# A change to a kernel

A Trainium2 kernel in Tile for eight cores. Each change is traced through the code before it is run; then its result is given, and at the end why.

## The inputs

From the reference program:

~~~python
kernel_name = 'mk_recurrent_d2_jaxref_r8_1ae5a8'
~~~

The reference program's inputs, by name, type and shape, before any split over the cores:

~~~text
L0_attn_x: bfloat16 [4, 1024, 256]
L0_attn_wq: bfloat16 [256, 256]
L0_attn_wk: bfloat16 [256, 256]
L0_attn_wv: bfloat16 [256, 256]
L0_attn_wo: bfloat16 [256, 256]
L0_ffn_w1: bfloat16 [704, 256]
L0_ffn_w2: bfloat16 [704, 256]
L0_ffn_w3: bfloat16 [256, 704]
L1_attn_W_attn: bfloat16 [256, 768]
L1_attn_b_attn: bfloat16 [768]
L1_attn_W_proj: bfloat16 [256, 256]
L1_attn_b_proj: bfloat16 [256]
L1_ffn_w_gate: bfloat16 [256, 1024]
L1_ffn_w_up: bfloat16 [256, 1024]
L1_ffn_w_down: bfloat16 [1024, 256]
~~~

## The kernel

This version passes the check below. Lines that stand in the diff are not repeated here, as marked.

~~~python
import numpy as np
import ml_dtypes
from concourse import bass, mybir
from concourse.libnrt import CoreAddress, logical_to_physical_core_id
from concourse.replica_groups import get_dma_mask_from_physical
AF = mybir.ActivationFunctionType
OP = mybir.AluOpType
AX = mybir.AxisListType
BF = mybir.dt.bfloat16
HF = mybir.dt.float16
F32 = mybir.dt.float32
I32 = mybir.dt.int32
ENG = mybir.EngineType
def input_shard_spec():
    return {}
def _peer(arm, rank):
    logical = arm.logical - arm.logical % 8 + rank
    phys = logical_to_physical_core_id(logical, arm.node_id_4)
    peer = CoreAddress.from_physical(phys)
    return peer.pnc, peer.rid, get_dma_mask_from_physical(arm.pa.phys, phys)
def kernel(tc, ins, outs):
    nc = tc.nc
    out = outs[0]
    with (
        tc.tile_pool(name="cst", bufs=1) as cst,
        tc.tile_pool(name="wk", bufs=2) as wk,
        tc.tile_pool(name="wk1", bufs=1) as wk1,
        tc.tile_pool(name="pp", bufs=4) as pp,
        tc.tile_pool(name="psS", bufs=2, space=bass.MemoryType.PSUM) as psS,
        tc.tile_pool(name="psO", bufs=2, space=bass.MemoryType.PSUM) as psO,
        tc.tile_pool(name="psM", bufs=2, space=bass.MemoryType.PSUM) as psM,
    ):
        K = _Kernel(tc, nc, ins, out, cst, wk, wk1, pp, psS, psO, psM)
        K.run()
class _Kernel:
    def __init__(self, tc, nc, ins, out, cst, wk, wk1, pp, psS, psO, psM):
        self.__dict__.update(locals())
    def T(self, shape, dt, name):
        return self.cst.tile(shape, dt, name=name)
    def misc(self, shape, dt=F32):
        return self.psM.tile(shape, dt, tag="m", name="m")
# ... lines 42 to 60 stand in the diff
        b = nc.sync.snap(pid // 2)
# ... lines 62 to 101 stand in the diff
            nc.vector.memset(t[64:128, 5, :], 0.0)
            src = ins["L0_ffn_" + nme]
            nc.sync.dma_start(out=t[:, 0:5, :], in_=src[0:640, :].rearrange("(o r) i -> r o i", r=128))
            nc.sync.dma_start(out=t[0:64, 5, :], in_=src[640:704, :])
            self.w12.append(t)
        self.w3 = T([128, 2, 704], BF, "r_w3")
        nc.sync.dma_start(out=self.w3[:], in_=ins["L0_ffn_w3"][:, :].rearrange("(o r) i -> r o i", r=128))
# ... lines 109 to 134 stand in the diff
        rs = self.wk.tile([128, n], F32, tag="rs" + tag, name="rs")
        for i, t in enumerate(tiles):
            nc.vector.bn_stats(st[:, i, :], t)
# ... lines 138 to 160 stand in the diff
        ps = self.misc([128, 512])
        nc.tensor.matmul(ps[:, 0:n], lhsT=self.ones32[:], rhs=sums[:], start=True, stop=True)
        g = self.T([128, n], F32, f"gam{n}")
        for i, c in enumerate(counts):
            nc.vector.tensor_scalar(
                out=g[:, i : i + 1], in0=ps[:, i : i + 1], scalar1=1.0 / c[0], scalar2=c[1], op0=OP.mult, op1=c[2]
            )
        th = self.T([128, 2, n], F32, f"th{n}")
        nc.vector.tensor_scalar(out=th[:, 0, :], in0=g[:], scalar1=0.5, scalar2=None, op0=OP.mult)
        nc.vector.tensor_scalar(out=th[:, 1, :], in0=g[:], scalar1=-0.5, scalar2=None, op0=OP.mult)
        return g, th
    def ternary(self, ap, th, i):
        nc, n = self.nc, ap.shape[1]
        a = self.wk1.tile([128, 1536], BF, tag="ta", name="ta")
        b = self.wk1.tile([128, 1536], BF, tag="tb", name="tb")
        nc.vector.tensor_scalar(out=a[:, :n], in0=ap, scalar1=th[:, 0, i : i + 1], scalar2=None, op0=OP.is_gt)
        nc.vector.tensor_scalar(out=b[:, :n], in0=ap, scalar1=th[:, 1, i : i + 1], scalar2=None, op0=OP.is_lt)
        nc.vector.tensor_tensor(out=ap, in0=a[:, :n], in1=b[:, :n], op=OP.subtract)
    def prep_l0_attn(self):
# ... lines 180 to 239 stand in the diff
                f = 3 * h + i
                n = min(128, 704 - 128 * f)
                for o in range(2):
                    nc.tensor.transpose(ps[0:n, i, 128 * o : 128 * o + 128], self.w3[:, o, 128 * f : 128 * f + n], self.ident[:])
            if h == 0:
                nc.vector.tensor_copy(self.w3T[:, 0:3, :], ps[:])
            else:
                nc.vector.tensor_copy(self.w3T[:, 3:5, :], ps[:, 0:2, :])
# ... lines 248 to 451 stand in the diff
                )
            kv = k[:].rearrange("p (a b) n -> p a b n", b=2)
            hi = self.wk1.tile([128, 2, 256], F32, tag="hi", name="hi")
            lo = self.wk1.tile([128, 2, 256], F32, tag="lo", name="lo")
            nc.vector.tensor_tensor(out=hi[:], in0=kv[:, :, 0, :], in1=kv[:, :, 1, :], op=OP.max)
            nc.vector.tensor_tensor(out=lo[:], in0=kv[:, :, 0, :], in1=kv[:, :, 1, :], op=OP.min)
            th = self.wk1.tile([128, 2, 256], F32, tag="thr", name="thr")
# ... lines 459 to 467 stand in the diff
                hf, j = divmod(i, 4)
# ... lines 469 to 517 stand in the diff
        for arm in self.tc.SwitchCoreId(engines=[ENG.Pool], n=128):
            me = arm.logical % 8
            if me != 0:
                pnc, rid, mask = _peer(arm, 0)
                cc.remote_dma(self.recv[ch][:, me, :, :], self.fo[ch][:], remote_sem=sem, pid=pnc, routing_id=rid, dma_engine_mask=mask)
# ... lines 523 to 530 stand in the diff
        ov = self.out[:, :, :].rearrange("b (t k q r) d -> k b q r t d", k=2, q=2, r=64)
        for r in range(8):
            src = self.fo[ch] if r == 0 else self.recv[ch][:, r, :, :]
            for k in range(2):
# ... lines 535 to 594 stand in the diff
~~~

## The check

Each version is built for the chip and then run in the instruction-level simulator with its race detector on. The run must end, and the outputs must be finite and agree with the reference within bounds. A version can fail by a data race, a semaphore race, a deadlock, NaN or inf, wrong values, a read of memory that it has not written, or a refusal by the build. The simulator fills memory that was never written with NaN and refuses most reads of bytes that still belong to an earlier tile. Tile gives a tile its slot at its first write; tiles of one tag take their slots in the order in which the code first writes them, while other ready work may be reordered; a deadlock over slots is found when the kernel is built.

## Change 1, to the kernel above

~~~diff
--- before.py
+++ after.py
@@ -42,19 +42,35 @@
     def run(self):
         nc, tc, T = self.nc, self.tc, self.T
         self.load_inputs()
-        self.oth1 = [T([128, 2, 256], HF, f"oth1_{c}") for c in range(2)]
+        self.XK = [[T([128, 2, 4, 2, 64], HF, f"xk{L}{c}") for c in range(2)] for L in range(2)]
+        self.xs = [T([128, 2, 4, 64], HF, f"xs{c}") for c in range(2)]
+        self.xr = [T([128, 2, 4, 64], HF, f"xr{c}") for c in range(2)]
         self.recv = [T([128, 8, 2, 256], BF, f"recv{c}") for c in range(2)]
-        for c in range(2):
-            nc.gpsimd.memset(self.recv[c][:], 0.0)
         with tc.collective(
             replica_groups=[list(range(8))],
-            shared_outs=[t[:] for t in (*self.oth1, *self.recv)],
+            shared_outs=[self.xr[c][:] for c in range(2)] + [t[:] for t in self.recv],
             sems=4,
         ) as cc:
             self.cc = cc
             self.body()
+    def const(self, a, dt, name):
+        t = self.T(list(a.shape), dt, name)
+        return t, self.nc.inline_tensor(a, name="c_" + name)
     def load_inputs(self):
         nc, T, ins = self.nc, self.T, self.ins
+        bfd = ml_dtypes.bfloat16
+        self.wa = {}
+        for nme in ("wq", "wk", "wv", "wo"):
+            t = T([128, 2, 256], BF, "r_" + nme)
+            nc.scalar.dma_start(out=t[:], in_=ins["L0_attn_" + nme][:, :].rearrange("(o r) i -> r o i", r=128))
+            self.wa[nme] = t
+        self.ident, d = self.const(np.eye(128, dtype=bfd), BF, "ident")
+        nc.gpsimd.dma_start(out=self.ident[:], in_=d[:, :])
+        self.identh, d = self.const(np.eye(128, dtype=np.float16), HF, "identh")
+        nc.gpsimd.dma_start(out=self.identh[:], in_=d[:, :])
+        hm = (np.arange(128)[:, None] // 16 == np.arange(8)[None, :]).astype(np.float32)
+        self.hmask, d = self.const(hm, F32, "hmask")
+        nc.gpsimd.dma_start(out=self.hmask[:], in_=d[:, :])
         pid = nc.sync.partition_id()
         p = nc.sync.snap(pid % 2)
         q = nc.sync.snap(1 - p)
@@ -62,40 +78,20 @@
         xv = ins["L0_attn_x"][:, :, :].rearrange("b (t k q r) d -> k b q r t d", k=2, q=2, r=64)
         self.xo = T([128, 4, 256], BF, "xo")
         self.xt = T([128, 4, 256], BF, "xt")
-        for k in range(2):
-            nc.sync.dma_start(
-                out=self.xo[64 * k : 64 * k + 64, :, :],
-                in_=xv[k][bass.ds(b, 1), bass.ds(p, 1)].rearrange("b q r t d -> (b q r) t d"),
-            )
-        for k in range(2):
-            nc.sync.dma_start(
-                out=self.xt[64 * k : 64 * k + 64, :, :],
-                in_=xv[k][bass.ds(b, 1), bass.ds(q, 1)].rearrange("b q r t d -> (b q r) t d"),
-            )
-        ident = nc.inline_tensor(np.eye(128, dtype=ml_dtypes.bfloat16), name="c_ident")
+        for dst, who in ((self.xo, p), (self.xt, q)):
+            for k in range(2):
+                nc.sync.dma_start(
+                    out=dst[64 * k : 64 * k + 64, :, :],
+                    in_=xv[k][bass.ds(b, 1), bass.ds(who, 1)].rearrange("b q r t d -> (b q r) t d"),
+                )
         m = np.zeros((2, 128, 64), np.float32)
         tri = np.arange(64)[:, None] <= np.arange(64)[None, :]
         m[:, :64] = tri
         m[1, 64:] = 1.0
-        masks = nc.inline_tensor(m.astype(ml_dtypes.bfloat16), name="c_masks")
-        s = np.zeros((128, 4), np.float32)
-        for c in range(4):
-            s[32 * c + 16, c] = 1.0
-        sel = nc.inline_tensor(s.astype(ml_dtypes.bfloat16), name="c_sel")
-        self.ident = T([128, 128], BF, "ident")
-        self.identh = T([128, 128], HF, "identh")
+        m = ((m - 1.0) * 1e30).astype(bfd)
+        masks = nc.inline_tensor(m, name="c_masks")
         self.mask = T([128, 64], BF, "mask")
-        self.sel = T([128, 4], BF, "sel")
-        nc.scalar.dma_start(out=self.ident[:], in_=ident[:, :])
-        identh = nc.inline_tensor(np.eye(128, dtype=np.float16), name="c_identh")
-        nc.scalar.dma_start(out=self.identh[:], in_=identh[:, :])
-        self.wa = {}
-        for nme in ("wq", "wk", "wv", "wo"):
-            t = T([128, 2, 256], BF, "r_" + nme)
-            nc.scalar.dma_start(out=t[:], in_=ins["L0_attn_" + nme][:, :].rearrange("(o r) i -> r o i", r=128))
-            self.wa[nme] = t
         nc.sync.dma_start(out=self.mask[:], in_=masks[bass.ds(p, 1), :, :].rearrange("o k j -> (o k) j"))
-        nc.sync.dma_start(out=self.sel[:], in_=sel[:, :])
         self.w12 = []
         for nme in ("w1", "w2"):
             t = T([128, 6, 256], BF, "r_" + nme)
@@ -109,26 +105,25 @@
         W = ins["L1_attn_W_attn"]
         self.wattn = T([128, 2, 768], BF, "wattn")
         nc.sync.dma_start(out=self.wattn[:], in_=W[:, :].rearrange("(c r) o -> r c o", r=128))
-        self.bq1 = T([128, 2, 2], BF, "bq1")
-        self.wp = T([128, 4, 256], BF, "wp")
-        nc.vector.memset(self.wp[:], 0.0)
-        wpv = ins["L1_attn_W_proj"][:, :].rearrange("(g c d) o -> c d g o", g=4, c=4)
-        for c in range(4):
-            nc.sync.dma_start(out=self.wp[32 * c : 32 * c + 16, :, :], in_=wpv[c])
         self.wpn = T([128, 2, 256], BF, "wpn")
         nc.sync.dma_start(out=self.wpn[:], in_=ins["L1_attn_W_proj"][:, :].rearrange("(c r) o -> r c o", r=128))
         self.bias = T([128, 6], BF, "bias")
         with nc.allow_non_contiguous_dma(reason="bias column"):
             nc.sync.dma_start(out=self.bias[:], in_=ins["L1_attn_b_attn"][:].rearrange("(c r) -> r c", r=128))
-        self.bp = T([1, 256], BF, "bp")
-        nc.sync.dma_start(out=self.bp[:], in_=ins["L1_attn_b_proj"][:].rearrange("(o r) -> o r", o=1))
+        self.bp = T([128, 256], BF, "bp")
+        nc.sync.dma_start(out=self.bp[:], in_=ins["L1_attn_b_proj"][:].rearrange("(o r) -> o r", o=1).to_broadcast([128, 256]))
         self.wg = T([128, 2, 1024], BF, "wg")
         self.wu = T([128, 2, 1024], BF, "wu")
         nc.sync.dma_start(out=self.wg[:], in_=ins["L1_ffn_w_gate"][:, :].rearrange("(c r) o -> r c o", r=128))
         nc.sync.dma_start(out=self.wu[:], in_=ins["L1_ffn_w_up"][:, :].rearrange("(c r) o -> r c o", r=128))
         self.wd = T([128, 2, 4, 256], BF, "wd")
         nc.sync.dma_start(out=self.wd[:], in_=ins["L1_ffn_w_down"][:, :].rearrange("(f g j) o -> g f j o", f=2, j=4))
-    def layernorm(self, tiles, outs, tag):
+    def copy(self, eng, dst, src):
+        if eng == "s":
+            self.nc.scalar.activation(dst, src, AF.Identity)
+        else:
+            self.nc.vector.tensor_copy(dst, src)
+    def layernorm(self, tiles, outs, tag, act=False):
         nc, n = self.nc, len(tiles)
         st = self.wk.tile([128, n, 6], F32, tag="st" + tag, name="st")
         mv = self.wk.tile([128, n, 2], F32, tag="mv" + tag, name="mv")
@@ -138,23 +133,31 @@
             nc.vector.bn_aggr(mv[:, i, :], st[:, i, :])
         nc.vector.tensor_scalar(out=rs[:], in0=mv[:, :, 1], scalar1=1e-5, scalar2=None, op0=OP.add)
         nc.gpsimd.tensor_tensor(out=rs[:], in0=rs[:], in1=self.mhalf[:, 0:n], op=OP.pow)
+        if act:
+            nb = self.wk.tile([128, n], F32, tag="nb" + tag, name="nb")
+            nc.vector.scalar_tensor_tensor(out=nb[:], in0=mv[:, :, 0], scalar=-1.0, in1=rs[:], op0=OP.mult, op1=OP.mult)
         for i, t in enumerate(tiles):
-            nc.vector.tensor_scalar(
-                out=outs[i], in0=t, scalar1=mv[:, i, 0:1], scalar2=rs[:, i : i + 1], op0=OP.subtract, op1=OP.mult
-            )
-    def transpose_tok(self, src, dst):
-        nc = self.nc
-        ps = self.misc([128, 2, 256], HF)
+            if act and i % 2:
+                nc.scalar.activation(outs[i], t, AF.Identity, bias=nb[:, i : i + 1], scale=rs[:, i : i + 1])
+            else:
+                nc.vector.tensor_scalar(
+                    out=outs[i], in0=t, scalar1=mv[:, i, 0:1], scalar2=rs[:, i : i + 1], op0=OP.subtract, op1=OP.mult
+                )
+    def transpose_tok(self, src, dst, eng):
+        nc = self.nc
+        ps = self.misc([128, 2, 4, 64], HF)
         for i in range(2):
             for c in range(2):
-                nc.tensor.transpose(ps[:, c, 128 * i : 128 * i + 128], src[i][:, 128 * c : 128 * c + 128], self.identh[:])
-        nc.vector.tensor_copy(dst, ps[:])
+                nc.tensor.transpose(
+                    ps[:, c, 2 * i : 2 * i + 2, :].rearrange("p k r -> p (k r)"), src[i][:, 128 * c : 128 * c + 128], self.identh[:]
+                )
+        self.copy(eng, dst, ps[:])
     def absmean(self, tiles, counts):
         nc, n = self.nc, len(tiles)
         sums = self.wk.tile([128, n], F32, tag=f"as{n}", name="as")
         for i, (ap, use_act) in enumerate(tiles):
             if use_act:
-                junk = self.wk1.tile([128, 1536], BF, tag="junk", name="junk")
+                junk = self.wk1.tile([128, 1536], BF, tag="ta", name="junk")
                 nc.scalar.activation(junk[:, : ap.shape[1]], ap, AF.Abs, accum_out=sums[:, i : i + 1])
             else:
                 nc.vector.tensor_reduce(out=sums[:, i : i + 1], in_=ap, axis=AX.X, op=OP.add, apply_absolute_value=True)
@@ -180,60 +183,38 @@
         nc, T = self.nc, self.T
         fl = lambda t: t[:].rearrange("p a b -> p (a b)")
         cnt = (65536.0, 1e-5, OP.max)
-        self.gam_a, th = self.absmean([(fl(self.wa[k]), i % 2 == 1) for i, k in enumerate(("wq", "wk", "wv", "wo"))], [cnt] * 4)
+        names = ("wq", "wk", "wv", "wo")
+        self.gam_a, th = self.absmean([(fl(self.wa[k]), i % 2 == 1) for i, k in enumerate(names)], [cnt] * 4)
         self.gqk = T([128, 1], F32, "gqk")
         nc.vector.tensor_tensor(out=self.gqk[:], in0=self.gam_a[:, 0:1], in1=self.gam_a[:, 1:2], op=OP.mult)
         self.go4 = T([128, 1], F32, "go4")
         nc.vector.tensor_scalar(out=self.go4[:], in0=self.gam_a[:, 3:4], scalar1=0.25, scalar2=None, op0=OP.mult)
-        for i, k in enumerate(("wq", "wk", "wv", "wo")):
+        self.wT = {}
+        for i, k in enumerate(names):
             self.ternary(fl(self.wa[k]), th, i)
-        self.wkT = T([128, 2, 256], BF, "wkT")
-        self.wvT = T([128, 2, 256], BF, "wvT")
-        for k, dst in (("wq", None), ("wk", self.wkT), ("wv", self.wvT)):
+            dst = T([128, 2, 256], BF, k + "T")
             ps = self.misc([128, 2, 256], BF)
             for c in range(2):
                 for o in range(2):
                     nc.tensor.transpose(ps[:, c, 128 * o : 128 * o + 128], self.wa[k][:, o, 128 * c : 128 * c + 128], self.ident[:])
-            if dst is not None:
-                nc.vector.tensor_copy(dst[:], ps[:])
-            else:
-                for c in range(2):
-                    for e in range(2):
-                        nc.vector.tensor_copy(
-                            self.wqe[0][:, c, e, :, e, :],
-                            ps[:, c, :].rearrange("p (a e d) -> p a e d", e=2, d=16)[:, :, e, :],
-                        )
-        wop = T([128, 2, 16, 32], BF, "wop")
-        nc.gpsimd.memset(wop[:], 0.0)
-        nc.gpsimd.tensor_copy(wop[:, :, :, 0:16], self.wa["wo"][:].rearrange("p o (h d) -> p o h d", d=16))
-        self.woT = T([128, 4, 256], BF, "woT")
-        for g2 in range(2):
-            ps = self.misc([128, 2, 256], BF)
-            for i in range(2):
-                g = 2 * g2 + i
-                for o in range(2):
-                    nc.tensor.transpose(
-                        ps[:, i, 128 * o : 128 * o + 128],
-                        wop[:, o, 4 * g : 4 * g + 4, :].rearrange("p h d -> p (h d)"),
-                        self.ident[:],
-                    )
-            nc.vector.tensor_copy(self.woT[:, 2 * g2 : 2 * g2 + 2, :], ps[:])
+            self.copy("s" if i < 3 else "v", dst[:], ps[:])
+            self.wT[k] = dst
     def prep_l0_ffn(self):
         nc, T = self.nc, self.T
         fl = lambda t: t[:].rearrange("p a b -> p (a b)")
         cnt = (704.0 * 256.0, 1e-8, OP.add)
         _, th = self.absmean([(fl(self.w12[0]), True), (fl(self.w12[1]), True), (fl(self.w3), True)], [cnt] * 3)
-        self.ternary(fl(self.w12[0]), th, 0)
-        self.ternary(fl(self.w12[1]), th, 1)
-        self.ternary(fl(self.w3), th, 2)
         self.w12T = [T([128, 2, 768], BF, f"w{k}T") for k in (1, 2)]
         for k in range(2):
+            self.ternary(fl(self.w12[k]), th, k)
             for c in range(2):
                 ps = self.misc([128, 768], BF)
                 for o in range(6):
                     nc.tensor.transpose(ps[:, 128 * o : 128 * o + 128], self.w12[k][:, o, 128 * c : 128 * c + 128], self.ident[:])
                 nc.vector.tensor_copy(self.w12T[k][:, c, :], ps[:])
+        self.ternary(fl(self.w3), th, 2)
         self.w3T = T([128, 6, 256], BF, "w3T")
+        nc.gpsimd.memset(self.w3T[64:128, 5, :], 0.0)
         for h in range(2):
             ps = self.misc([128, 3, 256], BF)
             for i in range(3):
@@ -248,204 +229,194 @@
                 nc.vector.tensor_copy(self.w3T[0:64, 5, :], ps[0:64, 2, :])
     def prep_l1(self):
         nc, T = self.nc, self.T
+        self.b1 = T([128, 6], F32, "b1")
+        nc.gpsimd.tensor_copy(self.b1[:], self.bias[:])
+        bvb = T([128, 2, 128], BF, "bvb")
         for c in range(2):
-            for e in range(2):
-                nc.gpsimd.tensor_copy(
-                    self.wqe[1][:, c, e, :, e, :],
-                    self.wattn[:, c, 0:256].rearrange("p (a e d) -> p a e d", e=2, d=16)[:, :, e, :],
+            nc.gpsimd.tensor_copy(bvb[:, c, :], self.bias[:, 4 + c : 5 + c].to_broadcast([128, 128]))
+        ps = self.misc([128, 256])
+        for c in range(2):
+            nc.tensor.matmul(ps[:], lhsT=bvb[:, c, :], rhs=self.wpn[:, c, :], start=c == 0, stop=c == 1)
+        self.bb4 = T([128, 256], F32, "bb4")
+        nc.vector.tensor_tensor(out=self.bb4[:], in0=ps[:], in1=self.bp[:], op=OP.add)
+        nc.vector.tensor_scalar(out=self.bb4[:], in0=self.bb4[:], scalar1=0.25, scalar2=None, op0=OP.mult)
+    def w_of(self, L, k):
+        if L == 0:
+            return self.wT[("wq", "wk", "wv")[k]][:]
+        return self.wattn[:, :, 256 * k : 256 * k + 256]
+    def proj_q(self, L, ch):
+        nc = self.nc
+        w, x = self.w_of(L, 0), self.XK[L][ch]
+        ps = self.misc([128, 2, 256])
+        for hp in range(2):
+            for c in range(2):
+                nc.tensor.matmul(ps[:, hp, :], lhsT=w[:, c, 128 * hp : 128 * hp + 128], rhs=x[:, c, :, 0, :], start=c == 0, stop=c == 1)
+        qs = self.wk.tile([128, 2, 256], HF, tag="qs", name="qs")
+        if L == 0:
+            nc.vector.tensor_scalar(out=qs[:], in0=ps[:], scalar1=self.gqk[:], scalar2=None, op0=OP.mult)
+        else:
+            for hp in range(2):
+                nc.vector.tensor_scalar(out=qs[:, hp, :], in0=ps[:, hp, :], scalar1=self.b1[:, hp : hp + 1], scalar2=None, op0=OP.add)
+        qp = [self.wk1.tile([128, 8, 256], HF, tag=f"qp{ch}{hp}", name="qp") for hp in range(2)]
+        for hp in range(2):
+            for h in range(8):
+                nc.vector.tensor_scalar(out=qp[hp][:, h, :], in0=qs[:, hp, :], scalar1=self.hmask[:, h : h + 1], scalar2=None, op0=OP.mult)
+        self.QP[L][ch] = qp
+    def proj_k(self, L, ch, eng):
+        nc = self.nc
+        w, x = self.w_of(L, 1), self.XK[L][ch]
+        for hp in range(2):
+            ps = self.misc([128, 512])
+            for c in range(2):
+                nc.tensor.matmul(
+                    ps[:], lhsT=w[:, c, 128 * hp : 128 * hp + 128], rhs=x[:, c, :, :, :].rearrange("p k s r -> p (k s r)"),
+                    start=c == 0, stop=c == 1,
                 )
-        self.b1 = T([128, 6], F32, "b1")
-        nc.vector.tensor_copy(self.b1[:], self.bias[:])
-        self.bqe = T([128, 2, 2], F32, "bqe")
-        for hp in range(2):
-            for e in range(2):
-                nc.vector.tensor_tensor(
-                    out=self.bqe[:, hp, e : e + 1], in0=self.b1[:, hp : hp + 1], in1=self.par[:, e : e + 1], op=OP.mult
-                )
-        ps = self.misc([128, 512])
-        for c in range(2):
-            nc.tensor.matmul(ps[0:1, 0:256], lhsT=self.bias[:, 4 + c : 5 + c], rhs=self.wpn[:, c, :], start=c == 0, stop=c == 1)
-        bb = T([1, 256], BF, "bb")
-        nc.vector.tensor_tensor(out=bb[:], in0=ps[0:1, 0:256], in1=self.bp[:], op=OP.add)
-        nc.sync.dma_start(out=self.wp[16:17, 0, :], in_=bb[:])
-    def proj_q(self, L, xo, ch):
-        nc = self.nc
-        for hp in range(2):
-            ps = self.misc([128, 2, 256])
-            for e in range(2):
-                for c in range(2):
-                    w = self.wqe[L][:, c, e, 4 * hp : 4 * hp + 4, :, :].rearrange("p a e d -> p (a e d)")
-                    nc.tensor.matmul(ps[:, e, :], lhsT=w, rhs=xo[:, c, :], start=c == 0, stop=c == 1)
-            dst = self.QT[L][:, hp, :, 256 * ch : 256 * ch + 256]
+            dst = self.KT[L][:, hp, 512 * ch : 512 * ch + 512]
             if L == 0:
-                nc.vector.tensor_scalar(out=dst, in0=ps[:], scalar1=self.gqk[:], scalar2=None, op0=OP.mult)
+                self.copy(eng, dst, ps[:])
+            elif eng == "s":
+                nc.scalar.activation(dst, ps[:], AF.Identity, bias=self.b1[:, 2 + hp : 3 + hp])
             else:
-                for e in range(2):
-                    nc.vector.tensor_scalar(out=dst[:, e, :], in0=ps[:, e, :], scalar1=self.bqe[:, hp, e : e + 1], scalar2=None, op0=OP.add)
-    def proj_k(self, L, xo, xt, ch):
-        nc = self.nc
-        for hp in range(2):
-            ps = self.misc([128, 2, 256])
-            for s, x in enumerate((xo, xt)):
-                for c in range(2):
-                    if L == 0:
-                        w = self.wkT[:, c, 128 * hp : 128 * hp + 128]
-                    else:
-                        w = self.wattn[:, c, 256 + 128 * hp : 384 + 128 * hp]
-                    nc.tensor.matmul(ps[:, s, :], lhsT=w, rhs=x[:, c, :], start=c == 0, stop=c == 1)
-            src = ps[:].rearrange("p s (k r) -> p k s r", r=64)
-            dst = self.KT[L][:, hp, 4 * ch : 4 * ch + 4, :, :]
-            if L == 0:
-                nc.vector.tensor_copy(dst, src)
-            else:
-                nc.vector.tensor_scalar(out=dst, in0=src, scalar1=self.b1[:, 2 + hp : 3 + hp], scalar2=None, op0=OP.add)
-    def proj_v(self, L, xo, xt, ch):
-        nc = self.nc
+                nc.vector.tensor_scalar(out=dst, in0=ps[:], scalar1=self.b1[:, 2 + hp : 3 + hp], scalar2=None, op0=OP.add)
+    def proj_v(self, L, ch, eng):
+        nc = self.nc
+        w, x = self.w_of(L, 2), self.XK[L][ch]
         for k2 in range(2):
             ps = self.misc([128, 2, 256])
             for i in range(2):
                 k = 2 * k2 + i
-                for s, x in enumerate((xo, xt)):
-                    for c in range(2):
-                        w = self.wvT[:, c, :] if L == 0 else self.wattn[:, c, 512:768]
-                        nc.tensor.matmul(
-                            ps[64 * s : 64 * s + 64, i, :], lhsT=x[:, c, 64 * k : 64 * k + 64], rhs=w, start=c == 0, stop=c == 1
-                        )
+                for c in range(2):
+                    nc.tensor.matmul(
+                        ps[:, i, :], lhsT=x[:, c, k, :, :].rearrange("p s r -> p (s r)"), rhs=w[:, c, :], start=c == 0, stop=c == 1
+                    )
             kb = 4 * ch + 2 * k2
             dst = self.VA[L][:, kb : kb + 2, :, 0:16]
             src = ps[:].rearrange("p i (h d) -> p i h d", d=16)
             if L == 0:
-                nc.vector.tensor_scalar(out=dst, in0=src, scalar1=self.gam_a[:, 2:3], scalar2=None, op0=OP.mult)
+                if eng == "s":
+                    nc.scalar.activation(dst, src, AF.Identity, scale=self.gam_a[:, 2:3])
+                else:
+                    nc.vector.tensor_scalar(out=dst, in0=src, scalar1=self.gam_a[:, 2:3], scalar2=None, op0=OP.mult)
             else:
-                nc.vector.tensor_copy(dst, src)
-    def attention(self, L, ch):
+                self.copy(eng, dst, src)
+    def attention(self, L, ch, hp):
         nc = self.nc
         if ch == 0:
-            units = [[(0, 0, 256, True)], [(1, 64, 192, True)], [(2, 128, 128, True), (3, 192, 64, True)]]
+            units = [[(0, 0, 256, 0)]]
         else:
-            units = [[(k, 0, 256, k == 4)] for k in range(5)]
-            units += [[(5, 64, 192, True)], [(6, 128, 128, True), (7, 192, 64, True)]]
-        last = units[-1][-1][0]
-        obs = []
-        for g in range(4):
-            hp, s2 = divmod(g, 2)
-            o = self.psO.tile([128, 256], F32, tag="o", name="o")
+            units = [[(k, 0, 256, 0)] for k in range(5)]
+        b = 4 * ch
+        units += [[(b + 1, 64, 192, 64)], [(b + 2, 128, 128, 128), (b + 3, 192, 64, 64)]]
+        last = [4 * ch + 1, 4 * ch + 3]
+        o = self.psO.tile([128, 2, 8, 17], F32, tag="o", name="o")
+        first = True
+        for g in range(2):
             for u in units:
-                s = self.psS.tile([128, 2, 512], F32, tag="s", name="s")
-                pt = self.pp.tile([128, 2, 512], BF, tag="p", name="p")
-                w = sum(x[2] for x in u)
-                off = 0
-                for kb, q0, n, _ in u:
-                    for e in range(2):
-                        for r in range(2):
-                            a = 32 * (2 * s2 + r)
+                s = self.psS.tile([128, 4, 256], F32, tag="s", name="s")
+                c0 = u[-1][3]
+                if c0:
+                    pt = self.PD[self.pd_i % len(self.PD)]
+                    self.pd_i += 1
+                else:
+                    pt = self.pp.tile([128, 4, 256], BF, tag="p", name="p")
+                for kb, q0, n, col in u:
+                    diag = kb >= 4 * ch
+                    for h in range(4):
+                        nc.tensor.matmul(
+                            s[:, h, col : col + n],
+                            lhsT=self.KT[L][:, hp, 128 * kb : 128 * kb + 128],
+                            rhs=self.QP[L][ch][hp][:, 4 * g + h, q0 : q0 + n],
+                            start=h % 2 == 0 and kb == u[0][0],
+                            stop=h % 2 == 1 and not diag,
+                        )
+                    if diag:
+                        for h2 in range(2):
                             nc.tensor.matmul(
-                                s[:, r, 2 * off + e * n : 2 * off + e * n + n],
-                                lhsT=self.KT[L][a : a + 32, hp, kb, :, :].rearrange("p s r -> p (s r)"),
-                                rhs=self.QT[L][a : a + 32, hp, e, 256 * ch + q0 : 256 * ch + q0 + n],
-                                start=True,
-                                stop=True,
+                                s[:, 2 * h2 : 2 * h2 + 2, col : col + 64],
+                                lhsT=self.ident[:],
+                                rhs=self.mask[:].unsqueeze(1).to_broadcast([128, 2, 64]),
+                                start=False,
+                                stop=kb == u[-1][0],
                             )
-                    off += n
-                nc.scalar.activation(pt[:, :, 0 : 2 * w], s[:, :, 0 : 2 * w], AF.Exp, scale=0.25)
-                off = 0
-                for kb, q0, n, diag in u:
-                    pv = pt[:, :, 2 * off : 2 * off + 2 * n].rearrange("p r (e n) -> p r e n", e=2)
-                    if diag:
-                        for r in range(2):
-                            blk = pv[:, r, :, 0:64]
-                            nc.gpsimd.tensor_tensor(
-                                out=blk, in0=blk, in1=self.mask[:].unsqueeze(1).to_broadcast([128, 2, 64]), op=OP.mult
+                nc.scalar.activation(pt[:, :, c0:256], s[:, :, c0:256], AF.Exp, scale=0.25)
+                for kb, q0, n, col in u:
+                    for tt in range(2):
+                        if q0 >= 128 * (tt + 1):
+                            continue
+                        a = col - q0 + 128 * tt if n >= 128 else 0
+                        for h in range(4):
+                            nc.tensor.matmul(
+                                o[:, tt, 4 * g + h, :],
+                                lhsT=pt[:, h, a : a + 128],
+                                rhs=self.VA[L][:, kb, 8 * hp + 4 * g + h, 0:17],
+                                start=first,
+                                stop=kb == last[1] and g == 1 and h == 3,
                             )
-                    for c in range(4):
-                        nc.tensor.matmul(
-                            o[32 * c : 32 * c + 32, q0 : q0 + n],
-                            lhsT=self.VA[L][:, kb, 4 * g + c, :],
-                            rhs=pv[:, c // 2, c % 2, :],
-                            start=kb == 0,
-                            stop=kb == last,
-                        )
-                    off += n
-            ob = self.wk.tile([128, 256], BF, tag=f"ob{g}", name="ob")
-            nc.vector.tensor_copy(ob[:], o[:])
-            obs.append(ob)
-        return obs
-    def finish(self, obs, wo, emit):
-        nc = self.nc
-        sm = self.misc([128, 2, 16])
-        for g in range(4):
-            for tt in range(2):
-                nc.tensor.matmul(
-                    sm[:, tt, 4 * g : 4 * g + 4], lhsT=obs[g][:, 128 * tt : 128 * tt + 128], rhs=self.sel[:], start=True, stop=True
-                )
-        rec = self.wk.tile([128, 2, 16], F32, tag="rec", name="rec")
-        nc.vector.reciprocal(rec[:], sm[:])
-        rb = self.wk1.tile([128, 2, 16, 32], BF, tag="rb", name="rb")
-        nc.vector.tensor_copy(rb[:], rec[:].unsqueeze(3).to_broadcast([128, 2, 16, 32]))
-        ons = []
-        for g in range(4):
-            r = self.misc([128, 256])
-            for tt in range(2):
-                nc.tensor.matmul(
-                    r[:, 128 * tt : 128 * tt + 128],
-                    lhsT=rb[:, tt, 4 * g : 4 * g + 4, :].rearrange("p h d -> p (h d)"),
-                    rhs=self.ident[:],
-                    start=True,
-                    stop=True,
-                )
-            on = self.wk.tile([128, 256], BF, tag=f"on{g}", name="on")
-            nc.vector.tensor_tensor(out=on[:], in0=obs[g][:], in1=r[:], op=OP.mult)
-            ons.append(on)
+                            first = False
+        idx = (2 * L + ch) * 2 + hp
+        nc.vector.tensor_copy(self.SM[:, idx, :, :], o[:, :, :, 16])
+        rec = self.wk.tile([128, 2, 8], F32, tag="rec", name="rec")
+        nc.vector.reciprocal(rec[:], self.SM[:, idx, :, :])
+        on = self.wk.tile([128, 2, 8, 16], BF, tag="on", name="on")
+        nc.vector.tensor_tensor(
+            out=on[:], in0=o[:, :, :, 0:16], in1=rec[:].unsqueeze(3).to_broadcast([128, 2, 8, 16]), op=OP.mult
+        )
+        ps = self.misc([128, 2, 128], BF)
         for tt in range(2):
-            y = self.misc([128, 256])
-            for g in range(4):
-                nc.tensor.matmul(y[:], lhsT=ons[g][:, 128 * tt : 128 * tt + 128], rhs=wo[:, g, :], start=g == 0, stop=g == 3)
-            emit(tt, y)
+            nc.tensor.transpose(ps[:, tt, :], on[:, tt, :, :].rearrange("p h d -> p (h d)"), self.ident[:])
+        ot = self.wk.tile([128, 2, 128], BF, tag=f"ot{hp}", name="ot")
+        nc.vector.tensor_copy(ot[:], ps[:])
+        return ot
+    def project(self, ots, w, emit):
+        nc = self.nc
+        y = self.misc([128, 2, 256])
+        for tt in range(2):
+            for c in range(2):
+                nc.tensor.matmul(y[:, tt, :], lhsT=ots[c][:, tt, :], rhs=w[:, c, :], start=c == 0, stop=c == 1)
+            emit(tt, y[:, tt, :])
     def gate(self, dst, ps):
         nc = self.nc
         t = self.wk.tile([128, 256], F32, tag="gt", name="gt")
         nc.scalar.activation(t[:], ps, AF.Tanh, scale=0.25)
         nc.vector.scalar_tensor_tensor(out=dst, in0=t[:], scalar=1.0, in1=ps, op0=OP.add, op1=OP.mult)
-    def ffn0(self, xo, ch):
-        nc = self.nc
+    def ffn0(self, ch):
+        nc = self.nc
+        x = self.XK[0][ch]
         h = self.wk.tile([128, 6, 256], BF, tag="h0", name="h0")
         for f in range(6):
-            n = min(128, 704 - 128 * f)
             ps = self.misc([128, 2, 256])
             for k in range(2):
                 for c in range(2):
                     nc.tensor.matmul(
-                        ps[0:n, k, :], lhsT=self.w12T[k][:, c, 128 * f : 128 * f + n], rhs=xo[:, c, :], start=c == 0, stop=c == 1
+                        ps[:, k, :], lhsT=self.w12T[k][:, c, 128 * f : 128 * f + 128], rhs=x[:, c, :, 0, :], start=c == 0, stop=c == 1
                     )
             t = self.wk.tile([128, 256], F32, tag="t0", name="t0")
-            nc.scalar.activation(t[0:n, :], ps[0:n, 0, :], AF.Tanh, scale=0.5)
-            nc.vector.scalar_tensor_tensor(out=h[0:n, f, :], in0=t[0:n, :], scalar=1.0, in1=ps[0:n, 1, :], op0=OP.add, op1=OP.mult)
+            nc.scalar.activation(t[:], ps[:, 0, :], AF.Tanh, scale=0.5)
+            nc.vector.scalar_tensor_tensor(out=h[:, f, :], in0=t[:], scalar=1.0, in1=ps[:, 1, :], op0=OP.add, op1=OP.mult)
         for tt in range(2):
             ps = self.misc([128, 256])
             for f in range(6):
-                n = min(128, 704 - 128 * f)
-                nc.tensor.matmul(
-                    ps[:], lhsT=h[0:n, f, 128 * tt : 128 * tt + 128], rhs=self.w3T[0:n, f, :], start=f == 0, stop=f == 5
-                )
+                nc.tensor.matmul(ps[:], lhsT=h[:, f, 128 * tt : 128 * tt + 128], rhs=self.w3T[:, f, :], start=f == 0, stop=f == 5)
             self.gate(self.gu[0][:, 2 * ch + tt, :], ps[:])
-    def ffn1(self, xo, ch):
-        nc = self.nc
+    def ffn1(self, ch):
+        nc = self.nc
+        x = self.XK[1][ch]
         hs = self.wk.tile([128, 2, 4, 256], BF, tag="hs", name="hs")
         for hf in range(2):
             h = self.wk.tile([128, 4, 256], F32, tag="h1", name="h1")
+            k = self.wk1.tile([128, 4, 256], F32, tag="k1", name="k1")
             for j in range(4):
                 ps = self.misc([128, 2, 256])
-                for k, w in enumerate((self.wg, self.wu)):
+                for kk, w in enumerate((self.wg, self.wu)):
                     for c in range(2):
                         wv = w[:, c, 512 * hf : 512 * hf + 512].rearrange("p (g j) -> p j g", j=4)[:, j, :]
-                        nc.tensor.matmul(ps[:, k, :], lhsT=wv, rhs=xo[:, c, :], start=c == 0, stop=c == 1)
+                        nc.tensor.matmul(ps[:, kk, :], lhsT=wv, rhs=x[:, c, :, 0, :], start=c == 0, stop=c == 1)
                 t = self.wk.tile([128, 256], F32, tag="t1", name="t1")
                 nc.scalar.activation(t[:], ps[:, 0, :], AF.Tanh, scale=0.5)
                 a = self.wk.tile([128, 256], F32, tag="a1", name="a1")
                 nc.vector.scalar_tensor_tensor(out=a[:], in0=t[:], scalar=1.0, in1=ps[:, 0, :], op0=OP.add, op1=OP.mult)
                 nc.vector.tensor_tensor(out=h[:, j, :], in0=a[:], in1=ps[:, 1, :], op=OP.mult)
-            k = self.wk1.tile([128, 4, 256], F32, tag="k1", name="k1")
-            for j in range(4):
                 nc.vector.tensor_scalar(
                     out=k[:, j, :].bitcast(I32), in0=h[:, j, :].bitcast(I32), scalar1=0x7FFFFFFC, scalar2=3 - j,
                     op0=OP.bitwise_and, op1=OP.bitwise_or,
@@ -459,9 +430,9 @@
             nc.vector.tensor_tensor(out=th[:, 0, :], in0=hi[:, 0, :], in1=hi[:, 1, :], op=OP.min)
             nc.vector.tensor_tensor(out=th[:, 1, :], in0=lo[:, 0, :], in1=lo[:, 1, :], op=OP.max)
             nc.vector.tensor_tensor(out=th[:, 0, :], in0=th[:, 0, :], in1=th[:, 1, :], op=OP.max)
-            m = self.wk1.tile([128, 4, 256], BF, tag="m1", name="m1")
-            nc.vector.tensor_tensor(out=m[:], in0=k[:], in1=th[:, 0:1, :].to_broadcast([128, 4, 256]), op=OP.is_ge)
-            nc.vector.tensor_tensor(out=hs[:, hf, :, :], in0=h[:], in1=m[:], op=OP.mult)
+            nc.vector.tensor_tensor(out=k[:], in0=k[:], in1=th[:, 0:1, :].to_broadcast([128, 4, 256]), op=OP.is_ge)
+            for j in range(4):
+                nc.gpsimd.tensor_tensor(out=hs[:, hf, j, :], in0=h[:, j, :], in1=k[:, j, :], op=OP.mult)
         for tt in range(2):
             ps = self.misc([128, 256])
             for i in range(8):
@@ -469,49 +440,40 @@
                 nc.tensor.matmul(
                     ps[:], lhsT=hs[:, hf, j, 128 * tt : 128 * tt + 128], rhs=self.wd[:, hf, j, :], start=i == 0, stop=i == 7
                 )
-            self.gate(self.gu[1][:, 2 * ch + tt, :], ps[:])
+            t = 2 * ch + tt
+            self.gate(self.gu[1][:, t, :], ps[:])
+            b = self.wk.tile([128, 256], F32, tag="bg", name="bg")
+            nc.gpsimd.tensor_tensor(out=b[:], in0=self.gu[1][:, t, :], in1=self.bb4[:], op=OP.mult)
+            nc.gpsimd.tensor_tensor(out=self.x1[:, t, :], in0=self.x1[:, t, :], in1=b[:], op=OP.add)
     def consts(self):
         nc, T = self.nc, self.T
         self.mhalf = T([128, 8], F32, "mhalf")
         nc.gpsimd.memset(self.mhalf[:], -0.5)
         self.ones32 = T([128, 128], F32, "ones32")
         nc.gpsimd.memset(self.ones32[:], 1.0)
-        self.wqe, self.QT, self.KT, self.VA, self.gu = [], [], [], [], []
+        self.QP, self.KT, self.VA, self.gu = [[None] * 2, [None] * 2], [], [], []
         for L in range(2):
-            w = T([128, 2, 2, 8, 2, 16], BF, f"wqe{L}")
-            nc.gpsimd.memset(w[:], 0.0)
-            self.wqe.append(w)
-            self.QT.append(T([128, 2, 2, 512], HF, f"QT{L}"))
-            self.KT.append(T([128, 2, 8, 2, 64], HF, f"KT{L}"))
-            v = T([128, 8, 16, 32], BF, f"VA{L}")
-            nc.gpsimd.memset(v[:, :, :, 16:32], 0.0)
+            self.KT.append(T([128, 2, 1024], HF, f"KT{L}"))
+            v = T([128, 8, 16, 18], BF, f"VA{L}")
             nc.gpsimd.memset(v[:, :, :, 16:17], 1.0)
             self.VA.append(v)
             self.gu.append(T([128, 4, 256], F32, f"gu{L}"))
-        par = np.zeros((128, 2), np.float32)
-        par[:, 0] = (np.arange(128) // 16) % 2 == 0
-        par[:, 1] = 1 - par[:, 0]
-        pd = nc.inline_tensor(par, name="c_par")
-        self.par = T([128, 2], F32, "par")
-        nc.sync.dma_start(out=self.par[:], in_=pd[:, :])
+        self.PD = [T([128, 4, 256], BF, f"pd{i}") for i in range(4)]
+        for t in self.PD:
+            nc.gpsimd.memset(t[:, :, 0:64], 0.0)
+        self.pd_i = 0
+        self.SM = T([128, 8, 2, 8], F32, "SM")
         self.x1 = T([128, 4, 256], F32, "x1")
-        self.xn1 = [T([128, 2, 256], HF, f"xn1_{c}") for c in range(2)]
-        self.xnT = [[T([128, 2, 256], HF, f"xnT{s}{c}") for c in range(2)] for s in range(2)]
         self.fo = [T([128, 2, 256], BF, f"fo{c}") for c in range(2)]
-    def send(self, dst, src, sem, rank_of):
-        for arm in self.tc.SwitchCoreId(engines=[ENG.Pool], n=128):
-            me = arm.logical % 8
-            to = rank_of(me)
-            if to is not None:
-                pnc, rid, mask = _peer(arm, to)
-                self.cc.remote_dma(dst(me), src, remote_sem=sem, pid=pnc, routing_id=rid, dma_engine_mask=mask)
+        for c in range(2):
+            nc.gpsimd.memset(self.recv[c][:], 0.0)
     def exchange(self, ch):
         cc = self.cc
         sem = cc.sems[ch]
         for arm in self.tc.SwitchCoreId(engines=[ENG.Pool], n=128):
             pnc, rid, mask = _peer(arm, (arm.logical % 8) ^ 1)
-            cc.remote_dma(self.oth1[ch][:], self.xn1[ch][:], remote_sem=sem, pid=pnc, routing_id=rid, dma_engine_mask=mask)
-            cc.wait_inc(sem, bin(mask).count("1"), acquire=[self.oth1[ch][:]])
+            cc.remote_dma(self.xr[ch][:], self.xs[ch][:], remote_sem=sem, pid=pnc, routing_id=rid, dma_engine_mask=mask)
+            cc.wait_inc(sem, bin(mask).count("1"), acquire=[self.xr[ch][:]])
     def collect(self, ch):
         nc, cc = self.nc, self.cc
         sem = cc.sems[2 + ch]
@@ -523,8 +485,6 @@
             else:
                 cnt = 0
                 for r in range(1, 8):
-                    pnc, rid, _ = _peer(arm, r)
-                    src = [k for k in range(128) if k // 8 == int(arm) // 8]
                     phys = logical_to_physical_core_id(arm.logical - arm.logical % 8 + r, arm.node_id_4)
                     cnt += bin(get_dma_mask_from_physical(phys, arm.pa.phys)).count("1")
                 cc.wait_inc(sem, cnt, acquire=[self.recv[ch][:]])
@@ -535,60 +495,62 @@
                 eng = nc.sync if k == 0 else nc.scalar
                 eng.dma_start(out=ov[k, r // 2, r % 2, :, 2 * ch : 2 * ch + 2, :], in_=src[64 * k : 64 * k + 64, :, :])
     def body(self):
-        nc = self.nc
         self.consts()
         xb = [[self.T([128, 256], HF, f"xb{s}{i}") for i in range(4)] for s in range(2)]
-        self.layernorm(
-            [self.xo[:, i, :] for i in range(4)] + [self.xt[:, i, :] for i in range(4)],
-            [xb[0][i][:] for i in range(4)] + [xb[1][i][:] for i in range(4)],
-            "0",
-        )
-        self.prep_l0_attn()
-        for ch in range(2):
+        for c in range(2):
+            self.layernorm(
+                [x[:, 2 * c + i, :] for x in (self.xo, self.xt) for i in range(2)],
+                [xb[s][2 * c + i][:] for s in range(2) for i in range(2)],
+                f"0{c}", act=True,
+            )
+            if c == 0:
+                self.prep_l0_attn()
             for s in range(2):
-                self.transpose_tok([xb[s][2 * ch][:], xb[s][2 * ch + 1][:]], self.xnT[s][ch][:])
-        for ch in range(2):
-            self.proj_k(0, self.xnT[0][ch], self.xnT[1][ch], ch)
-            self.proj_q(0, self.xnT[0][ch], ch)
-            self.proj_v(0, self.xnT[0][ch], self.xnT[1][ch], ch)
-        obs = self.attention(0, 0)
+                self.transpose_tok([xb[s][2 * c][:], xb[s][2 * c + 1][:]], self.XK[0][c][:, :, :, s, :], "v" if s else "s")
+            self.proj_k(0, c, "s" if c == 0 else "v")
+            self.proj_q(0, c)
+            self.proj_v(0, c, "s" if c == 0 else "v")
+        a = [self.attention(0, 0, hp) for hp in range(2)]
         self.prep_l0_ffn()
         self.prep_l1()
-        for ch in range(2):
-            self.ffn0(self.xnT[0][ch], ch)
-        obs2 = self.attention(0, 1)
-        self.l0_end(obs, 0)
+        self.ffn0(0)
+        b = [self.attention(0, 1, 0)]
+        self.l0_end(a, 0)
         self.l1_start(0)
-        self.l0_end(obs2, 1)
-        obs = self.attention(1, 0)
-        self.ffn1(self.xn1[0], 0)
+        self.ffn0(1)
+        b += [self.attention(0, 1, 1)]
+        self.l0_end(b, 1)
+        a = [self.attention(1, 0, hp) for hp in range(2)]
         self.l1_start(1)
-        obs2 = self.attention(1, 1)
-        self.ffn1(self.xn1[1], 1)
-        self.l1_end(obs, 0)
-        self.l1_end(obs2, 1)
-    def l0_end(self, obs, ch):
+        self.ffn1(0)
+        self.l1_end(a, 0)
+        b = [self.attention(1, 1, hp) for hp in range(2)]
+        self.ffn1(1)
+        self.l1_end(b, 1)
+    def l0_end(self, ots, ch):
         nc = self.nc
         def emit(tt, y):
             t = 2 * ch + tt
             m = self.wk.tile([128, 256], F32, tag="ym", name="ym")
-            nc.vector.scalar_tensor_tensor(out=m[:], in0=y[:], scalar=self.go4[:], in1=self.gu[0][:, t, :], op0=OP.mult, op1=OP.mult)
+            nc.vector.scalar_tensor_tensor(out=m[:], in0=y, scalar=self.go4[:], in1=self.gu[0][:, t, :], op0=OP.mult, op1=OP.mult)
             nc.vector.tensor_tensor(out=self.x1[:, t, :], in0=m[:], in1=self.xo[:, t, :], op=OP.add)
-        self.finish(obs, self.woT, emit)
+        self.project(ots, self.wT["wo"], emit)
         xb = [self.wk.tile([128, 256], HF, tag=f"xb1{i}", name="xb1") for i in range(2)]
         self.layernorm([self.x1[:, 2 * ch + i, :] for i in range(2)], [x[:] for x in xb], "1")
-        self.transpose_tok([x[:] for x in xb], self.xn1[ch][:])
+        self.transpose_tok([x[:] for x in xb], self.xs[ch][:], "v")
         self.exchange(ch)
+        nc.vector.tensor_copy(self.XK[1][ch][:, :, :, 0, :], self.xs[ch][:])
+        nc.vector.tensor_copy(self.XK[1][ch][:, :, :, 1, :], self.xr[ch][:])
     def l1_start(self, ch):
-        self.proj_q(1, self.xn1[ch], ch)
-        self.proj_k(1, self.xn1[ch], self.oth1[ch], ch)
-        self.proj_v(1, self.xn1[ch], self.oth1[ch], ch)
-    def l1_end(self, obs, ch):
+        self.proj_q(1, ch)
+        self.proj_k(1, ch, "v")
+        self.proj_v(1, ch, "v")
+    def l1_end(self, ots, ch):
         nc = self.nc
         def emit(tt, y):
             t = 2 * ch + tt
             m = self.wk.tile([128, 256], F32, tag="ym", name="ym")
-            nc.vector.scalar_tensor_tensor(out=m[:], in0=y[:], scalar=0.25, in1=self.gu[1][:, t, :], op0=OP.mult, op1=OP.mult)
+            nc.vector.scalar_tensor_tensor(out=m[:], in0=y, scalar=0.25, in1=self.gu[1][:, t, :], op0=OP.mult, op1=OP.mult)
             nc.vector.tensor_tensor(out=self.fo[ch][:, tt, :], in0=m[:], in1=self.x1[:, t, :], op=OP.add)
-        self.finish(obs, self.wp, emit)
+        self.project(ots, self.wpn, emit)
         self.collect(ch)
~~~

### Trace

1. The diff, in order.
- `run`: `oth1` goes. `XK`, `xs` and `xr` come. The `recv` memset leaves its place in front of `tc.collective`, and `shared_outs` is now `xr` and `recv`.
- `load_inputs`: `const` helper, `ident`/`identh`/`hmask` on the Pool queue, mask as 0/-1e30, `bp` broadcast.
- `layernorm`: ScalarE option. `transpose_tok`: 4-D target. `absmean`: junk shares tag `ta`.
- Prep: `wT` for four weights, `w3T` zero rows, `bb4`.
- Projections: `QP` per head, `KT` as [128,2,1024], `VA` width 18.
- `attention`: new score and output tiles, `PD`, `SM`, `ot`. `project` replaces `finish`.
- FFNs: 128-row chunks, `k1` reused as mask, bias added into `x1`.
- `consts`: `PD` zeroing, and `nc.gpsimd.memset(self.recv[c][:], 0.0)`. `send` goes; `exchange` uses `xs`/`xr`. `body` is reordered.

2. Score tile. `s` is [128,4,256] F32, 4096 bytes, two banks with two heads each. `start=h % 2 == 0 and kb == u[0][0]` clears bank 0 at h=0 and bank 1 at h=2. Do h=1 and h=3 add onto stale data? The Trainium skill's PSUM page says a matmul without the first flag overwrites where the bit is clear, so they overwrite. For the pair (kb 2, kb 3), kb=2 takes columns 128..255 and kb=3 columns 64..127; the latter are still clear. The mask matmul then adds to columns already written. Exp reads 64..255, all of it written. Closed.

3. `PD` indices. Unit (1,64,192,64): tt=0 gives a=0, where columns 0..63 are zero and 64..127 are queries 64..127; tt=1 gives a=128. For kb=2, tt=0 is skipped and tt=1 gives a=128. For kb=3, n=64 gives a=0: zeros stand for queries 128..191, and columns 64..127 are queries 192..255. For ch=1 the same holds with b=4. The zeros come from `memset(t[:, :, 0:64], 0.0)`, and exp writes only 64..255, so reuse does not disturb them.

4. Output tile. `o` is 2*8*17*4 = 1088 bytes, one bank. Only the first matmul starts; each later region finds clear bits on all four quadrants and overwrites first. Column 16 sums the `VA` ones. The read follows the final matmul through the tile dependency. PSUM banks: psS 4, psO 2, psM 2, eight in all.

5. Projections. Keys run (k s r) in `KT`, and `lhsT=x[:, c, k, :, :]` gives V rows in (s r), the same 128-key order. Query block 2i+kk comes from `2 * i : 2 * i + 2`. `qp` is masked per head by `hmask`, so a 128-row contraction yields one head. Tags `qp{ch}{hp}` have one slot; the L1 first writes for ch 0 come after `attention(0, 0, hp)`, and for ch 1 after `attention(0, 1, 1)`. No cycle.

6. Weights and biases. `wT["wo"]` is [in, c, out] with c = hp, which is what `project` indexes. `w12` rows past 704 are zero, so `h` is zero there, and `w3T[64:128, 5]` is memset: no NaN. For L1, `bb4` = 0.25*(bv Wp + bp), and `x1 += gu*bb4` in `ffn1(ch)` precedes `l1_end(ch)`, after the layernorm has read `x1`. Pool operands are all in SBUF. In the ScalarE layernorm, `nb` = -mean*rs is written before use. The shared `ta` tag is merely serial.

7. Space, in bytes per partition. Constants come to about 123,300 plus 400 of small tiles. `wk` is 2 x (20,992 + 640), about 43,264. `wk1` is 6144 + 16384 + 4096 + 6144 = 32,768. `pp` is 8,192. The sum is about 207,900 against about 212,800, which fits.

8. `exchange`. `xs[ch]` is written by the copy and sent. `xr[ch]` is received only by `remote_dma` and read after `acquire=[self.xr[ch][:]]`. No local write to `xr` exists, as with `oth1` earlier. Closed by the acquire.

9. `recv`. The earlier text ran the memset, then entered `tc.collective(... shared_outs=...)`, so whatever the entry tells peers about these buffers came after the zeros. Now `self.body()` runs inside the block and `consts` issues the memset there. The writers of rank 0's `recv[ch][:, me]` are ranks 1..7, through `cc.remote_dma(self.recv[ch][:, me, :, :], ...)`. What tells rank 5 that rank 0's memset has finished? Sems 0 and 1 join only `(arm.logical % 8) ^ 1`, so rank 0 trades with rank 1 and no other. Rank 5 trades with rank 4. `collect` carries signals toward rank 0, never from it.

10. Could local tracking close it? Rank 0's `wait_inc(sem, cnt, acquire=[self.recv[ch][:]])` comes after the memset in its own program, but this orders rank 0's reads, not a peer's write. Only the entry's readiness remains, and it belongs to the `with` line, ahead of `body`. The Trainium skill's overview says engines synchronise only through semaphores, and no semaphore runs from that memset to ranks 2..7. In time the memset is early and the sends late, so values would probably be right, but the two writes stay unordered.

11. Could rank 1's chain cover the others? Rank 1 sends only to rank 0, so ranks 2..7 learn nothing through it.

12. Weighing. The attention rewrite, slots, masks and space hold. The standing fault is the local `recv` memset inside the collective against remote writes from ranks 2..7. It holds on every schedule if readiness is given at entry; how the collective emits readiness is not printed, which leaves some room for a pass. The forecast is a report of two unordered writes to rank 0's `recv`.

Verdict before the run: it fails with a data race (chance of passing: 35 in 100).

### Result

The version failed with a data race.

~~~text
concourse.bass_interp.WorkerRaceCondition: Worker process crashed during simulation: 1 (exit code 1)
Worker 1 raised bass_rust.RaceCondition: Multi-core race on recv0_171: prior op issued by core 0, current op issued by core 3 (detected on core 0)
WRITE(recv0_171) without proper synchronization with prior op WRITE(recv0_171) which is core 0 Pool instruction #16, but this WRITE is only synchronized with core 0 Pool instructions through #4.
Prior Instruction I-200 :  PL Memset wait:S[DMAHOSTGEN0_88]>=16 out=[dt.bfloat16@recv0_171_set:[[4096, 128], [1, 4096]]] mode=Const constant=0  layer=timed_kernel
Current Instruction I-2468 :  PL RemoteDMAHostgenTriggerAnt wait:S[monotonic_255]>=R[Pool_monotonic_255_cnt] out=[dt.bfloat16@recv0_171_set+1536:[[4096, 128], [1, 512]]] in=[dt.bfloat16@fo0_198_set:[[512, 128], [1, 512]]] local_sem_update=SyncUpdate(sync_type='semaphore', id=128, ant_name='DMAHOSTGEN3_88', update_mode='sem-add-imm', update_value=16, update_reg=None) dma_engine_masks=[65535] alu_ops=[0] n_srcs=[1] n_dsts=[1] dst_core_ids=[4] dst_routing_ids=[0] dst_write_sems=[103] dst_write_sem_names=['collective_2_88'] src_core_ids=[256] src_read_sems=[256] src_read_sem_names=['']  layer=time [cut]
Prior Instruction Traceback:
File "kernel.py", line 34, in kernel
K.run()
File "kernel.py", line 55, in run
self.body()
File "kernel.py", line 498, in body
self.consts()
File "kernel.py", line 469, in consts
nc.gpsimd.memset(self.recv[c][:], 0.0)
Current Instruction Traceback:
File "kernel.py", line 34, in kernel
K.run()
File "kernel.py"
~~~

## Trying a fix

Step 9 found this fault. The message's I-200 is core 0's memset of recv0_171, Pool instruction #16; core 3's RemoteDMA write at offset 1536 is ordered only through #4. The zeros must precede the `tc.collective` entry again, for both buffers.

~~~diff
--- before.py
+++ after.py
@@ -47,4 +47,6 @@
         self.xr = [T([128, 2, 4, 64], HF, f"xr{c}") for c in range(2)]
         self.recv = [T([128, 8, 2, 256], BF, f"recv{c}") for c in range(2)]
+        for c in range(2):
+            nc.gpsimd.memset(self.recv[c][:], 0.0)
         with tc.collective(
             replica_groups=[list(range(8))],
@@ -466,6 +468,4 @@
         self.x1 = T([128, 4, 256], F32, "x1")
         self.fo = [T([128, 2, 256], BF, f"fo{c}") for c in range(2)]
-        for c in range(2):
-            nc.gpsimd.memset(self.recv[c][:], 0.0)
     def exchange(self, ch):
         cc = self.cc
~~~

Both memsets again stand ahead of the collective's entry, as in the passing version, so the readiness given there covers them and every peer's send follows the zeros. No tile, size or semaphore count changes. `xr` has no local write, so the slip has no second place. The remaining risk is a fault in the rewritten attention or its values that the race hid; steps 2 to 7 make that unlikely. Chance of passing: 86 in 100.

The patched version passed the check.

The pass confirms that the order on `recv` is restored and that no second fault hid behind the race; the patched version was not run on a chip. The patch cures the fault and gives up only the later place of the two memsets. That the entry's readiness covers them, as the forecast says, is inferred, since the lines that emit it are not printed. No other printed place needs mending.

## Why change 1 failed

The deciding rule comes from the message together with the code: a peer's write must be ordered after the owner's earlier write to the same bytes. Before the change the zeroing stood ahead of the `with tc.collective(...)` line, whose `shared_outs` lists `recv`. That the entry is the ordering point is likely, not printed; the pass agrees with it.

On a chip, only the checker objects: the memset is at the start of core 0's Pool work, and core 3 sends after both layers, though no run on a chip shows it.

The trace in hindsight. The forecast of change 1 was right. Step 9 decided it, and steps 10 and 11 hold: neither `acquire` nor rank 1's chain orders the peers' writes. The two runs bear out step 12's reading of readiness at entry, though its emission stays unprinted. The patched version builds and passes, so the space of step 7 suffices, while its exact total is unconfirmed. Step 8's conclusion on `xr` also stands, as the patched version passes with those lines unchanged.

To carry over. When a local initialisation of a collective's `shared_outs` buffer moves inside the `with tc.collective` block, check that some later signal from the owner, directly or through other cores, orders every peer's write to the buffer after the initialisation.
